# A change to a kernel

A Trainium2 kernel in raw Bass for eight cores. Each change is traced through the code before it is run; then its result is given, and at the end why.

## The inputs

From the reference program:

~~~python
kernel_name = 'mk_cond_resid_d1_seqx_r2_7c2c72'
_drawn_inputs = setup_inputs
def setup_inputs(seed: int=0):
    np.random.seed(seed)
    _w = jnp.asarray
    def _rec_inputs():
        import jax
        import jax.numpy as jnp
        _rk = jax.random.key(seed)
        x = 7.22e-05 + 1 * jax.random.normal(jax.random.fold_in(_rk, 1), (32, 512, 512), jnp.float32)
        _lenS = 512 - jax.random.randint(jax.random.fold_in(_rk, 7), (32,), 0, max(1, 512 // 4) + 1, jnp.int32)
        _lenS2 = 512 - jax.random.randint(jax.random.fold_in(_rk, 8), (32,), 0, max(1, 512 // 4) + 1, jnp.int32)
        cond_512 = 0.0061147 + 1.02565 * jax.random.normal(jax.random.fold_in(_rk, 11), (32, 256), jnp.float32)
        return (x, cond_512)
    x, cond_512 = _rec_inputs()
    def _L0_cond_setup():
        import jax, jax.numpy as jnp
        import numpy as np
        import math
        HEAD_NUM = 16
        EPS = 1e-08
        def modulated_linear(x, s, aff_w, aff_b, w, b):
            style = s @ aff_w.T + aff_b
            w_mod = w[None, :, :] * style[:, None, :]
            demod = jax.lax.rsqrt(jnp.sum(w_mod * w_mod, axis=2) + EPS)
            w_mod = w_mod * demod[:, :, None]
            return jnp.einsum('bni,boi->bno', x, w_mod) + b
        key = jax.random.key(seed)
        ks = jax.random.split(key, 6)
        B, N, F, S = (8, 512, 512, 256)
        return {'x': jax.random.normal(ks[0], (B, N, F), dtype=jnp.float32), 's': jax.random.normal(ks[1], (B, S), dtype=jnp.float32), 'k_aff_w': jax.random.normal(ks[2], (F, S), dtype=jnp.float32) * 0.02, 'k_aff_b': jnp.ones((F,), dtype=jnp.float32), 'k_w': jax.random.normal(ks[3], (F, F), dtype=jnp.float32) * 0.02, 'k_b': jnp.zeros((F,), dtype=jnp.float32), 'o_aff_w': jax.random.normal(ks[4], (F, S), dtype=jnp.float32) * 0.02, 'o_aff_b': jnp.ones((F,), dtype=jnp.float32), 'o_w': jax.random.normal(ks[5], (F, F), dtype=jnp.float32) * 0.02, 'o_b': jnp.zeros((F,), dtype=jnp.float32)}
    _L0_cond_all = _L0_cond_setup()
    _L0_cond_in = {k: v for k, v in _L0_cond_all.items() if k in ('k_aff_w', 'k_aff_b', 'k_w', 'k_b', 'o_aff_w', 'o_aff_b', 'o_w', 'o_b')}
    del _L0_cond_all
    return {'x': x, 'cond_512': cond_512, 'L0_cond_k_aff_w': _L0_cond_in['k_aff_w'], 'L0_cond_k_aff_b': _L0_cond_in['k_aff_b'], 'L0_cond_k_w': _L0_cond_in['k_w'], 'L0_cond_k_b': _L0_cond_in['k_b'], 'L0_cond_o_aff_w': _L0_cond_in['o_aff_w'], 'L0_cond_o_aff_b': _L0_cond_in['o_aff_b'], 'L0_cond_o_w': _L0_cond_in['o_w'], 'L0_cond_o_b': _L0_cond_in['o_b']}
def setup_inputs(seed=0):
    import zlib
    import numpy as np
    out = dict(_drawn_inputs(seed))
    spreads = {'L0_cond_k_aff_b': (1.0, 0.2),
     'L0_cond_k_b': (0.0, 0.1),
     'L0_cond_o_aff_b': (1.0, 0.2),
     'L0_cond_o_b': (0.0, 0.1)}
    factors = {}
    for name, (base, spread) in spreads.items():
        noise = np.random.default_rng([zlib.crc32(name.encode()), seed]).standard_normal(out[name].shape)
        drawn = base * np.exp(spread * noise) if base else spread * noise
        out[name] = jnp.asarray(drawn.astype(out[name].dtype))
    for name, factor in factors.items():
        out[name] = (out[name] * factor).astype(out[name].dtype)
    return out
~~~

## The kernel

This version passes the check below. Parts that the changes do not touch are left out, as marked.

~~~python
from contextlib import ExitStack
import concourse.bass as bass
from concourse import mybir
from concourse.alu_op_type import AluOpType as ALU
F32 = mybir.dt.float32
F32R = mybir.dt.float32r
ACT = mybir.ActivationFunctionType
AX_X = mybir.AxisListType.X
P = 128
CORES = 8
B = 32 // CORES
N, F, S = 512, 512, 256
H, D = 16, 32
C = F // P
SC = S // P
HC = H // C
G = N // P
Q = 4
QT = P // Q
PAIRS = QT // 2
OCT = QT // 8
BLK = 2 * H
NQ = B * Q
SCALE = float(D) ** -0.5
EPS = 1e-8
DMA = 16
AFF_BK, AFF_BO, BIAS_O, BIAS_KO = (C * n for n in range(4))
BIAS_K = 4 * C
COND = BIAS_K + H
PAIR_MASK = COND + SC * 32
PART = PAIR_MASK + 2
IDENT = PART + B
CONSTS = IDENT + P
HALF = P // 2
ITEMS = [("k", b, c, None) for b in range(B) for c in range(C)]
ITEMS += [("o", b, c, None) for b in range(B - 1) for c in range(C)]
ITEMS += [("o", B - 1, c, half) for half in range(2) for c in range(C)]
FIRST_O = B * C
LAST_O = FIRST_O + (B - 1) * C
ROUNDS = NQ // 2
FILLS = [[8, 9], [10, 11], [12, 13], [14, 15], [16, 17], [18, 19], [20, 21], [22, 23]]
AFTER = FILLS[-1][-1] + 1
SPLITS = {3: ("o", 0), 5: ("o", 1), 7: ("o", 2)}
HEADS = {0: [4, 5, 6, 7], 2: [8, 9], 3: [10, 11], 4: [12, 13], 5: [14, 15]}
BIASES = {3: 0, 4: 1, 6: 2}
AV_FIRST = (4, 6)
def in_other_bank(p):
    return 2 <= p < C or p >= AFTER and (p - AFTER) % 4 >= 2
def in_front(p):
    return max((o for o in range(p) if (in_other_bank(o), o % 2) == (in_other_bank(p), p % 2)), default=None)
def splits_in_front(kind, b):
    return b - 1 if kind == "k" else B - 1 + b
def place_of(c, hh):
    return C * hh + c
def build(nc, x, consts_in, turn_in, k_aff_t, k_w_t, o_aff_t, o_w_t, out):
    x_v = x.rearrange("b (c p) n -> b c p n", p=P)
    out_v = out.rearrange("b (c p) n -> b c p n", p=P)
    wk_v = k_w_t.rearrange("(c p) o -> c p o", p=P)
    with ExitStack() as ctx:
        def sb(name, shape, dtype=F32):
            return ctx.enter_context(nc.sbuf_tensor(name, shape, dtype))
        consts = sb("consts", [P, CONSTS])
        to_group = sb("to_group", [P, HC, P])
        wk = sb("wk", [P, 2, C, F], F32R)
        wo = sb("wo", [P, 2, C, F], F32R)
        style = sb("style", [P, 2, C, B])
        style_sq = sb("style_sq", [P, 2, C, 32])
        var_k = sb("var_k", [P, C, B])
        root_of_k = sb("root_of_k", [P, H, B])
        demod_k = sb("demod_k", [P, H, B])
        root_of_ko = sb("root_of_ko", [P, C, B])
        demod_ko = sb("demod_ko", [P, C, B])
        var_o = sb("var_o", [P, C, B])
        root_of_o = sb("root_of_o", [P, C, B])
        demod_o = sb("demod_o", [P, C, B])
        small = sb("small", [P, 1])
        xs = sb("xs", [P, B, C, N])
        split = sb("split", [P, 2, 2, C, N], F32R)
        ks = sb("ks", [P, G, C, P])
        kt_in = sb("kt_in", [P, H, P])
        kt = sb("kt", [P, P, H])
        kd = sb("kd", [P, G, 2 * PAIRS, BLK])
        vs = sb("vs", [P, Q * OCT, P])
        ex = sb("ex", [P, 2, 512])
        mx = sb("mx", [P, 2, 32])
        inv = sb("inv", [P, 2, 32])
        weights = sb("weights", [P, 2, 2, 512])
        pt = sb("pt", [P, 2, 2 * OCT * G // 2, P])
        ot = sb("ot", [P, 2, H, P])
        oc = sb("oc", [P, G, C, P])
        aff_o = sb("aff_o", [P, SC, F])
        rows_o = sb("rows_o", [P, F])
        prob, turned = weights[:, 0, :, :], weights[:, 1, :, :]
        wk_t = ks[:, :, :, :].rearrange("p g c t -> p g (c t)")
        wk_of = kt_in[:, :, :].rearrange("p h t -> p (h t)").rearrange("p (c f) -> p c f", c=C)
        wk_sq = ot[:, 0, :, :].rearrange("p h t -> p (h t)").rearrange("p (c f) -> p c f", c=C)
        wo_sq = ot[:, 1, :, :].rearrange("p h t -> p (h t)").rearrange("p (c f) -> p c f", c=C)
        wo_t = oc[:, :, :, :].rearrange("p g c t -> p g (c t)")
        aff_k = vs[:, :, :].rearrange("p u f -> p (u f)")[:, 0:SC * F].rearrange("p (k f) -> p k f", k=SC)
        ot_last = ot[:, (B - 1) % 2, :, :].rearrange("p h t -> p (h t)").rearrange("p (s h t) -> p s h t", s=2, h=H)
        oc_last = oc[:, :, :, :].rearrange("p g c t -> p (g c t)").rearrange("p (s g c t) -> p s g c t", s=2, g=G, c=C)
        ident = consts[:, IDENT:IDENT + P]
        cond = consts[:, COND:COND + SC * 32].rearrange("p (k b) -> p k b", k=SC)
        part = consts[:, PART:PART + B]
        pair_mask = consts[:, PAIR_MASK:PAIR_MASK + 2]
        names = """
            consts_loaded turn_loaded aff_o_loaded wo_loaded zeroed
            style_k_ps style_o_ps var_k_ps turned_k_ps var_o_ps wk_squared wo_squared wk_hi wk_lo wo_hi wo_lo
            padded parts_ps parts_out factors_k factors_ko factors_o root_k root_ko root_o split_hi split_lo proj_ps
            wk_act half_ps kt_act kt_dve oc_act proj_out kt_ready kd_landed s_ps v_ps
            max_ready shifted exp_ready sum_ready inv_ready inv_masked
            prob_ready turned pt_act pt_dve pt_pool vs_ready av_ps ot_ready x3_biased x_biased o_out stored""".split()
        s = {name: ctx.enter_context(nc.semaphore(name)) for name in names}
        def sems(name, count):
            return [ctx.enter_context(nc.semaphore(f"{name}{n}")) for n in range(count)]
        aff_k_loaded = sems("aff_k_loaded", 2)
        wk_loaded = sems("wk_loaded", C)
        x0_loaded = sems("x0_loaded", C)
        x_loaded = sems("x_loaded", B)
        kt_landed = sems("kt_landed", B)
        kt_pool = sems("kt_pool", B)
        oc_landed = sems("oc_landed", B + 1)
        oc_pool = sems("oc_pool", B + 1)
        def bank_pair(name):
            return ctx.enter_context(nc.psum_tensor(name, [P, 2, 512], F32))
        ps_p = bank_pair("ps_p")
        ps_s = bank_pair("ps_s")
        ps_v = bank_pair("ps_v")
        ps_a = bank_pair("ps_a")
        REGROUP = [(hh, g) for g in range(G) for hh in range(HC)]
        LAST_OF_SP = [REGROUP[0::3], REGROUP[0::2]]
        LAST_OF_ACT = REGROUP[1::3]
        LAST_OF_POOL = [REGROUP[2::3], REGROUP[1::2]]
        def by_group(tile):
            return tile.rearrange("p (g t) -> p g t", g=G)
        def half_of(tile, half):
            return by_group(tile)[:, :, HALF * half:HALF * half + HALF]
        def k_rows(b):
            return oc if b == 2 else ks
        OF_POOL = REGROUP[4::2]
        OF_SP = [hg for hg in REGROUP if hg not in OF_POOL]
        K_SP, K_POOL = REGROUP[0::2], REGROUP[1::2]
        def kt_dma(eng, b, hh, g):
            dst = kt_in[32 * g:32 * g + 32, C * hh:C * hh + C, :]
            return eng.dma_start(dst, k_rows(b)[32 * hh:32 * hh + 32, g, :, :])
        def kd_dma(eng, r, g):
            rows, k = slice(32 * g, 32 * g + 32), 2 * r % Q
            return eng.dma_start(kd[rows, g, :, :].rearrange("p n f -> p (n f)"),
                                 kt[rows, QT * k:QT * k + 2 * QT, :].rearrange("p t h -> p (t h)"))
        def oc_dma(eng, b, hh, g):
            return eng.dma_start(oc[32 * hh:32 * hh + 32, g, :, :], ot[32 * g:32 * g + 32, b % 2, HC * hh:HC * hh + HC, :])
        def oc_last_dma(eng, half, hh, g):
            return eng.dma_start(oc_last[32 * hh:32 * hh + 32, half, g, :, :],
                                 ot_last[32 * g:32 * g + 32, half, HC * hh:HC * hh + HC, :])
        def operand(kind, b, i, half):
            if kind == "k":
                return xs[:, b, i, :]
            return oc[:, :, i, :] if half is None else oc_last[:, half, :, i, :]
        def bank_of(p):
            return (ps_a if in_other_bank(p) else ps_p)[:, p % 2, :]
        def late_bank(p):
            return (ps_v if p < 2 else ps_s)[:, p % 2, :]
        block = ctx.enter_context(nc.Block())
        @block.sync
        def _(sp):
            def load():
                affine = k_aff_t.rearrange("(k p) i -> p k i", p=P)
                sp.dma_start(aff_k[:, :, 0:F // 2], affine[:, :, 0:F // 2]).then_inc(aff_k_loaded[0], DMA)
                sp.dma_start(consts[:, :], consts_in).then_inc(s["consts_loaded"], DMA)
                for c in range(2):
                    sp.dma_start(wk_t[:, c, :], wk_v[c]).then_inc(wk_loaded[c], DMA)
                    sp.dma_start(xs[:, 0, c, :], x_v[0, c]).then_inc(x0_loaded[c], DMA)
                sp.dma_start(aff_k[:, :, F // 2:F], affine[:, :, F // 2:F]).then_inc(aff_k_loaded[1], DMA)
                for c in range(2, C):
                    sp.dma_start(wk_t[:, c, :], wk_v[c]).then_inc(wk_loaded[c], DMA)
                for c in range(2, C):
                    sp.dma_start(xs[:, 0, c, :], x_v[0, c]).then_inc(x0_loaded[c], DMA)
                sp.dma_start(to_group[:, :, :], turn_in).then_inc(s["turn_loaded"], DMA)
                sp.dma_start(xs[:, 1, :, :], x_v[1].rearrange("c p n -> p c n")).then_inc(x_loaded[1], DMA)
                sp.dma_start(wo_t[:, :, :], o_w_t.rearrange("(c p) o -> p c o", p=P)).then_inc(s["wo_loaded"], DMA)
                sp.dma_start(aff_o[:, :, :], o_aff_t.rearrange("(k p) i -> p k i", p=P)).then_inc(s["aff_o_loaded"], DMA)
            def load_x(b):
                sp.dma_start(xs[:, b, :, :], x_v[b].rearrange("c p n -> p c n")).then_inc(x_loaded[b], DMA)
            def regroup_k(b, part):
                sp.wait_ge(s["proj_out"], C * b)
                if b > 1:
                    sp.wait_ge(s["kt_ready"], Q * (b - 1))
                for hh, g in K_SP[4 * part:4 * part + 4]:
                    kt_dma(sp, b, hh, g).then_inc(kt_landed[b], DMA)
            def diagonal(r):
                if r < 2:
                    sp.wait_ge(s["kt_dve"], C)
                else:
                    sp.wait_ge(s["kt_ready"], 2 * r - 2)
                if r == 0:
                    sp.wait_ge(s["zeroed"], 1)
                else:
                    sp.wait_ge(s["s_ps"], r)
                for g in range(G):
                    kd_dma(sp, r, g).then_inc(s["kd_landed"], DMA)
            def regroup_out(b, part):
                sp.wait_ge(s["ot_ready"], Q * b + Q)
                if b == 0:
                    sp.wait_ge(kt_landed[2], len(K_SP) * DMA)
                    sp.wait_ge(kt_pool[2], len(K_POOL) * DMA)
                else:
                    sp.wait_ge(s["split_lo"], C * (B - 1 + b))
                for hh, g in OF_SP[part]:
                    oc_dma(sp, b, hh, g).then_inc(oc_landed[b], DMA)
            def regroup_last(half):
                sp.wait_ge(s["ot_ready"], NQ - 2 + 2 * half)
                if half == 0:
                    sp.wait_ge(s["split_lo"], C * (2 * B - 2))
                for hh, g in LAST_OF_SP[half]:
                    oc_last_dma(sp, half, hh, g).then_inc(oc_landed[B - 1 + half], DMA)
            def store(b, c):
                done = C * b + c + 1 if b < B - 1 else C * B + c + 1
                sp.wait_ge(s["o_out"], done)
                sp.dma_start(out_v[b, c], xs[:, b, c, :]).then_inc(s["stored"], DMA)
            load()
            sp.wait_ge(s["proj_ps"], C)
            load_x(2)
            diagonal(0)
            load_x(3)
            diagonal(1)
            for part in range(2):
                regroup_k(1, part)
            diagonal(2)
            regroup_k(2, 0)
            diagonal(3)
            regroup_k(2, 1)
            regroup_out(0, slice(0, 4))
            diagonal(4)
            regroup_out(0, slice(4, 10))
            diagonal(5)
            for part in range(2):
                regroup_k(3, part)
            regroup_out(1, slice(0, 5))
            diagonal(6)
            regroup_out(1, slice(5, 10))
            diagonal(7)
            for c in range(C):
                store(0, c)
            regroup_out(2, slice(0, 10))
            for c in range(2):
                store(1, c)
            regroup_last(0)
            regroup_last(1)
            for c in range(2, C):
                store(1, c)
            for b in range(2, B):
                for c in range(C):
                    store(b, c)
            sp.wait_ge(s["stored"], B * C * DMA)
        @block.tensor
        def _(pe):
            def warm_up(bank, count):
                pe.wait_ge(s["padded"], 2)
                zeros = ex[:, 0, 0:2 * P]
                for _ in range(count):
                    nc.tensor.matmul(bank[:, 0:2 * P], zeros[:, 0:P], zeros, start=True, stop=True)
            def style_k(bank, half):
                if half == 0:
                    pe.wait_ge(s["consts_loaded"], DMA)
                pe.wait_ge(aff_k_loaded[half], DMA)
                for c in range(2 * half, 2 * half + 2):
                    for k in range(SC):
                        last = nc.tensor.matmul(bank[:, B * c:B * c + B], aff_k[:, k, P * c:P * c + P],
                                                cond[:, k, 0:B], start=(k == 0), stop=(k == SC - 1))
                last.then_inc(s["style_k_ps"], 1)
            def style_o(bank):
                pe.wait_ge(s["kt_act"], C)
                pe.wait_ge(s["aff_o_loaded"], DMA)
                for c in range(C):
                    for k in range(SC):
                        last = nc.tensor.matmul(bank[:, B * c:B * c + B], aff_o[:, k, P * c:P * c + P],
                                                cond[:, k, 0:B], start=(k == 0), stop=(k == SC - 1))
                last.then_inc(s["style_o_ps"], 1)
            def partial_rows(bank, chunks, columns, rows):
                for k in range(chunks):
                    last = nc.tensor.matmul(bank[32 * k:32 * k + 32, :], columns[:, k, :], rows[:, k, :],
                                            start=True, stop=True)
                last.then_inc(s["parts_ps"], 1)
            def sum_parts(n, chunks, rows, bank, done):
                pe.wait_ge(s["parts_out"], n)
                used = slice(0, 32 * chunks)
                for c in range(C):
                    last = nc.tensor.matmul(bank[:, B * c:B * c + B], rows[used, P * c:P * c + P], part[used, :],
                                            start=True, stop=True)
                last.then_inc(s[done], 1)
            def turn_variance(bank):
                pe.wait_ge(s["turn_loaded"], DMA)
                pe.wait_ge(s["factors_k"], 5)
                for hh in range(HC):
                    last = nc.tensor.matmul(bank[:, C * B * hh:C * B * hh + C * B], to_group[:, hh, :],
                                            var_k[:, :, :].rearrange("p c b -> p (c b)"), start=True, stop=True)
                last.then_inc(s["turned_k_ps"], 1)
            def bank_free(p):
                o = in_front(p)
                if p in (AFTER + 2, AFTER + 3):
                    pe.wait_ge(s["ot_ready"], NQ - 2 + p % 2 + 1)
                elif o < C:
                    pe.wait_ge(s["kt_act"], o + 1)
                elif o < FIRST_O:
                    pe.wait_ge(s["proj_out"], o - C + 1)
                else:
                    pe.wait_ge(s["o_out"], o - FIRST_O + 1)
            def first_keys(p, half):
                bank = bank_of(p) if half == 0 else late_bank(p)
                for hh in range(HC):
                    for i in range(2 * half, 2 * half + 2):
                        if p == 0 and hh == 0:
                            pe.wait_ge(s["wk_act"], i + 1)
                            pe.wait_ge(x0_loaded[i], DMA)
                        for g in range(G):
                            last = nc.tensor.matmul(bank[32 * g:32 * g + 32, P * hh:P * hh + P],
                                                    wk_of[:, i, P * p + D * hh:P * p + D * hh + D],
                                                    xs[:, 0, i, P * g:P * g + P], start=(i % 2 == 0), stop=(i % 2 == 1))
                last.then_inc(s["half_ps" if half == 0 else "proj_ps"], 1)
            def projection(p):
                kind, b, c, half = ITEMS[p]
                w, w_lo = (wk, s["wk_lo"]) if kind == "k" else (wo, s["wo_lo"])
                n = splits_in_front(kind, b)
                bank = bank_of(p)
                if half is not None:
                    bank = bank[:, 0:G * HALF]
                operands = C * n + (C if half else 0)
                bank_free(p)
                for i in range(C):
                    if c == 0:
                        pe.wait_ge(s["split_lo"], operands + i + 1)
                        if n in (0, B - 1):
                            pe.wait_ge(w_lo, i + 1)
                    for a, d in ((0, 0), (0, 1), (1, 0)):
                        moving = split[:, n % 2, d, i, :]
                        if half is not None:
                            moving = half_of(moving, half)
                        last = nc.tensor.matmul(bank, w[:, a, i, P * c:P * c + P], moving,
                                                start=(i == 0 and a == d), stop=(i == C - 1 and a == 1))
                last.then_inc(s["proj_ps"], 1)
            def scores(r):
                pe.wait_ge(s["kd_landed"], (r + 1) * G * DMA)
                if r > 0:
                    pe.wait_ge(s["shifted"], 2 * r)
                for q in (2 * r, 2 * r + 1):
                    for u in range(OCT):
                        for pair in range(4):
                            tok = QT * (q % Q) + 8 * u + 2 * pair
                            column = 64 * (OCT * (q % 2) + u)
                            for half in range(2):
                                rows = slice(64 * half, 64 * half + 64)
                                last = nc.tensor.matmul(
                                    ps_s[32 * pair:32 * pair + 32, half, column:column + 64],
                                    kt[rows, tok:tok + 2, :].rearrange("p t h -> p (t h)"),
                                    kd[rows, 2 * half:2 * half + 2, PAIRS * (q % 2) + 4 * u + pair, :],
                                    start=True, stop=True)
                last.then_inc(s["s_ps"], 1)
            def values(q):
                k = q % Q
                if q >= 2:
                    pe.wait_ge(s["vs_ready"], q - 1)
                for u in range(OCT):
                    tok = QT * k + 8 * u
                    last = nc.tensor.transpose(ps_v[:, q % 2, P * u:P * u + P],
                                               kt[:, tok:tok + 8, :].rearrange("p t h -> p (t h)"), ident)
                last.then_inc(s["v_ps"], 1)
            def attention(r):
                pe.wait_ge(s["vs_ready"], 2 * r + 2)
                pe.wait_ge(s["pt_act"], 2 * r + 2)
                pe.wait_ge(s["pt_dve"], 2 * r + 2)
                pe.wait_ge(s["pt_pool"], 2 * r + 2)
                if r > 0:
                    pe.wait_ge(s["ot_ready"], 2 * r)
                elif r == 0:
                    pe.wait_ge(s["factors_o"], 3)
                for q in (2 * r, 2 * r + 1):
                    for u in range(OCT):
                        n = OCT * (q % 2) + u
                        for g in range(G):
                            for half in range(2):
                                rows = slice(64 * half, 64 * half + 64)
                                last = nc.tensor.matmul(
                                    ps_a[32 * g:32 * g + 32, half, 64 * n:64 * n + 64],
                                    vs[rows, OCT * (q % Q) + u, 32 * g:32 * g + 32],
                                    pt[rows, g // 2, 2 * n + g % 2, 64 * half:64 * half + 64],
                                    start=True, stop=True)
                last.then_inc(s["av_ps"], 1)
            warm_up(ps_s[:, 1, :], 4)
            style_k(ps_v[:, 0, :], 0)
            warm_up(ps_s[:, 1, :], 9)
            first_keys(0, 0)
            style_k(ps_v[:, 0, :], 1)
            first_keys(1, 0)
            pe.wait_ge(s["factors_k"], 4)
            pe.wait_ge(s["wk_squared"], C)
            partial_rows(ps_v[:, 1, :], C, style_sq[:, 0, :, :], wk_sq)
            first_keys(2, 0)
            sum_parts(1, C, ex[:, 0, :], ps_s[:, 0, :], "var_k_ps")
            first_keys(3, 0)
            turn_variance(ps_s[:, 1, :])
            first_keys(0, 1)
            first_keys(1, 1)
            first_keys(2, 1)
            pe.wait_ge(s["factors_k"], 9)
            first_keys(3, 1)
            style_o(ps_a[:, 0, :])
            projection(C)
            projection(C + 1)
            pe.wait_ge(s["factors_o"], 2)
            pe.wait_ge(s["wo_squared"], C)
            partial_rows(ps_a[:, 1, :], C, style_sq[:, 1, :, :], wo_sq)
            projection(C + 2)
            sum_parts(2, C, rows_o[:, :], ps_a[:, 0, :], "var_o_ps")
            projection(C + 3)
            for r in range(ROUNDS):
                scores(r)
                values(2 * r)
                values(2 * r + 1)
                if r in AV_FIRST:
                    attention(r - 1)
                projection(FILLS[r][0])
                if r > 0 and r not in AV_FIRST:
                    attention(r - 1)
                for p in FILLS[r][1:]:
                    projection(p)
            attention(ROUNDS - 1)
            for p in range(AFTER, len(ITEMS)):
                projection(p)
        @block.scalar
        def _(act):
            def weight_high(w, w_t, i, done):
                nc.scalar.activation(w[:, 0, i, :], w_t[:, i, :], ACT.Copy).then_inc(s[done], 1)
            def scale_wk(i):
                act.wait_ge(wk_loaded[i], DMA)
                act.wait_ge(s["factors_k"], 1 + i // 2 * 2)
                nc.scalar.activation(wk_of[:, i, :], wk_t[:, i, :], ACT.Copy,
                                     scale=style[:, 0, i, 0:1]).then_inc(s["wk_act"], 1)
            def split_high(kind, b, i, half=None):
                dst = split[:, splits_in_front(kind, b) % 2, 0, i, :]
                if kind == "o":
                    dst = by_group(dst) if half is None else half_of(dst, half)
                nc.scalar.activation(dst, operand(kind, b, i, half), ACT.Copy,
                                     scale=style[:, "ko".index(kind), i, b:b + 1]).then_inc(s["split_hi"], 1)
            def slot_free(kind, b):
                n = splits_in_front(kind, b)
                if n >= 2:
                    act.wait_ge(s["proj_ps"], C * n)
            def split_x(b, i):
                if i == 0:
                    slot_free("k", b)
                    act.wait_ge(x_loaded[b], DMA)
                split_high("k", b, i)
            def split_out(b, i):
                if i == 0:
                    slot_free("o", b)
                    act.wait_ge(oc_landed[b], len(OF_SP) * DMA)
                    act.wait_ge(oc_pool[b], len(OF_POOL) * DMA)
                split_high("o", b, i)
            def split_last_out(half):
                b = B - 1
                if half == 0:
                    slot_free("o", b)
                act.wait_ge(oc_landed[b + half], len(LAST_OF_SP[half]) * DMA)
                act.wait_ge(oc_pool[B - 1 + half], len(LAST_OF_POOL[half]) * DMA)
                if half == 0:
                    act.wait_ge(s["oc_act"], len(LAST_OF_ACT) * DMA)
                for i in range(C):
                    split_high("o", b, i, half)
            def first_keys_out(p):
                _, b, c, _ = ITEMS[p]
                act.wait_ge(s["half_ps"], p + 1)
                for hh in range(HC):
                    n = place_of(c, hh)
                    last = nc.scalar.activation(kt[:, :, n], bank_of(p)[:, P * hh:P * hh + P], ACT.Identity,
                                                bias=consts[:, BIAS_K + n:BIAS_K + n + 1],
                                                scale=demod_k[:, n, b:b + 1])
                last.then_inc(s["kt_act"], 1)
            def regroup_last():
                act.wait_ge(s["ot_ready"], NQ - 2)
                act.wait_ge(s["split_lo"], C * (2 * B - 2))
                for hh, g in LAST_OF_ACT:
                    oc_last_dma(act, 0, hh, g).then_inc(s["oc_act"], DMA)
            def project_out(p):
# ... lines 484 to 491 left out
                elif b == 3 and c == 0:
                    act.wait_ge(kt_landed[1], len(K_SP) * DMA)
                    act.wait_ge(kt_pool[1], len(K_POOL) * DMA)
                nc.scalar.activation(k_rows(b)[:, :, c, :], by_group(bank_of(p)), ACT.Identity,
                                     bias=consts[:, BIAS_KO + c:BIAS_KO + c + 1],
                                     scale=demod_ko[:, c, b:b + 1]).then_inc(s["proj_out"], 1)
            def add_bias(b, c):
                rows = xs[:, b, c, :]
                if b == 0:
                    act.wait_ge(s["proj_ps"], C)
                else:
                    act.wait_ge(s["split_lo"], C * b)
                nc.scalar.activation(rows, rows, ACT.Identity,
                                     bias=consts[:, BIAS_O + c:BIAS_O + c + 1]).then_inc(s["x_biased"], 1)
            def load_sqrt():
                act.wait_ge(s["padded"], 1)
                nc.scalar.activation(small[:, :], small[:, :], ACT.Sqrt)
            def load_exp():
                nc.scalar.activation(small[:, :], consts[:, BIAS_O:BIAS_O + 1], ACT.Exp)
            def parts_out(n, bank, rows):
                act.wait_ge(s["parts_ps"], n)
                nc.scalar.activation(rows, bank, ACT.Copy).then_inc(s["parts_out"], 1)
            def exps(q):
                act.wait_ge(s["shifted"], q + 1)
                nc.scalar.activation(ex[:, q % 2, :], ex[:, q % 2, :], ACT.Exp, scale=SCALE).then_inc(s["exp_ready"], 1)
            def spread(q):
                act.wait_ge(s["turned"], q + 1)
                if q == 0:
                    act.wait_ge(s["zeroed"], 2)
                if q >= 2:
                    act.wait_ge(s["av_ps"], q // 2)
                for pair in range(2):
                    rows = slice(32 * pair, 32 * pair + 32)
                    last = nc.scalar.activation(
                        pt[rows, q % 2, :, 32 * pair:32 * pair + 32],
                        turned[rows, q % 2, :].rearrange("p (n f) -> p n f", f=32), ACT.Copy)
                last.then_inc(s["pt_act"], 1)
            def values_out(q):
                k = q % Q
                act.wait_ge(s["v_ps"], q + 1)
                if q >= Q:
                    act.wait_ge(s["av_ps"], q // 2 - 1)
                nc.scalar.activation(vs[:, OCT * k:OCT * k + OCT, :],
                                     ps_v[:, q % 2, :].rearrange("p (u f) -> p u f", u=OCT),
                                     ACT.Copy).then_inc(s["vs_ready"], 1)
            def attention_out(r, half):
                b, k = divmod(2 * r, Q)
# ... lines 539 to 542 left out
                if b < B - 1:
                    dst = ot[:, b % 2, :, QT * k:QT * k + 2 * QT]
                else:
                    dst = ot_last[:, k // 2, :, :]
                nc.scalar.activation(dst.rearrange("p h (n e t) -> p e n t h", e=2, t=4)[:, half, :, :, :],
# ... lines 548 to 584 left out
            for r in range(ROUNDS):
# ... lines 586 to 601 left out
                if r in BIASES:
                    for c in range(C if r == 3 else 2):
                        add_bias(BIASES[r], c)
                if FILLS[r][1] < FIRST_O:
# ... lines 606 to 620 left out
        def _(dve):
            def weight_low(w, w_t, i, high, done):
                dve.wait_ge(s[high], i + 1)
                nc.vector.tensor_tensor(w[:, 1, i, :], w_t[:, i, :], w[:, 0, i, :].bitcast(F32),
                                        ALU.subtract).then_inc(s[done], 1)
            def split_low(kind, b, i, half=None):
                n = splits_in_front(kind, b)
                high, low = split[:, n % 2, 0, i, :], split[:, n % 2, 1, i, :]
                if kind == "o":
                    high, low = (by_group(t) if half is None else half_of(t, half) for t in (high, low))
                dve.wait_ge(s["split_hi"], C * n + (C if half else 0) + i + 1)
                nc.vector.scalar_tensor_tensor(out=low, in0=operand(kind, b, i, half),
                                               scalar=style[:, "ko".index(kind), i, b:b + 1], in1=high.bitcast(F32),
                                               op0=ALU.mult, op1=ALU.subtract).then_inc(s["split_lo"], 1)
            def styles(m, bank, chunks, done, n):
                bias = consts[:, (AFF_BK, AFF_BO)[m]:(AFF_BK, AFF_BO)[m] + C]
                cols = slice(B * chunks.start, B * chunks.stop)
                nc.vector.tensor_tensor(style[:, m, chunks, :], bank[:, cols].rearrange("p (c b) -> p c b", b=B),
                                        bias[:, chunks].unsqueeze(2).to_broadcast([P, chunks.stop - chunks.start, B]),
                                        ALU.add).then_inc(s[done], 1)
                dve.wait_ge(s[done], n)
                nc.vector.tensor_tensor(style_sq[:, m, chunks, 0:B], style[:, m, chunks, :], style[:, m, chunks, :],
                                        ALU.mult).then_inc(s[done], 1)
            def add_eps(var, bank, ready, done):
                dve.wait_ge(s[ready], 1)
                nc.vector.tensor_scalar(var, bank[:, 0:C * B].rearrange("p (c b) -> p c b", c=C),
                                        EPS, None, ALU.add).then_inc(s[done], 1)
            def inverse_root(var, tmp, res, root, done, n):
                dve.wait_ge(s[root], 1)
                nc.vector.reciprocal(res, tmp).then_inc(s[done], 1)
                dve.wait_ge(s[done], n + 1)
                nc.vector.tensor_tensor(tmp, res, res, ALU.mult).then_inc(s[done], 1)
                dve.wait_ge(s[done], n + 2)
                nc.vector.scalar_tensor_tensor(out=tmp, in0=tmp, scalar=-0.5, in1=var,
                                               op0=ALU.mult, op1=ALU.mult).then_inc(s[done], 1)
                dve.wait_ge(s[done], n + 3)
                nc.vector.scalar_tensor_tensor(out=res, in0=tmp, scalar=1.5, in1=res,
                                               op0=ALU.add, op1=ALU.mult).then_inc(s[done], 1)
            def first_keys_out(p):
                _, b, c, _ = ITEMS[p]
                dve.wait_ge(s["proj_ps"], p + 1)
                dve.wait_ge(s["kt_act"], p + 1)
                for hh in range(HC):
                    n = place_of(c, hh)
                    last = nc.vector.scalar_tensor_tensor(out=kt[:, :, n], in0=late_bank(p)[:, P * hh:P * hh + P],
                                                          scalar=demod_k[:, n, b:b + 1], in1=kt[:, :, n],
                                                          op0=ALU.mult, op1=ALU.add)
                last.then_inc(s["kt_dve"], 1)
            def by_token(tile):
                return tile.rearrange("p (n j) -> p n j", j=H)
            def across(columns):
                return columns.unsqueeze(2).to_broadcast([P, 32, H])
            def maxima(q):
                r = q % 2
                dve.wait_ge(s["s_ps"], q // 2 + 1)
                nc.vector.tensor_reduce(mx[:, r, :], by_token(ps_s[:, r, :]), AX_X, ALU.max).then_inc(s["max_ready"], 1)
            def shift(q):
                r = q % 2
                if q >= 2:
                    dve.wait_ge(s["prob_ready"], q - 1)
                dve.wait_ge(s["max_ready"], q + 1)
                nc.vector.tensor_tensor(by_token(ex[:, r, :]), by_token(ps_s[:, r, :]), across(mx[:, r, :]),
                                        ALU.subtract).then_inc(s["shifted"], 1)
            def sums(q):
                r = q % 2
                dve.wait_ge(s["exp_ready"], q + 1)
                nc.vector.tensor_reduce(mx[:, r, :], by_token(ex[:, r, :]), AX_X, ALU.add).then_inc(s["sum_ready"], 1)
            def inverses(q):
                r = q % 2
                dve.wait_ge(s["sum_ready"], q + 1)
                nc.vector.reciprocal(inv[:, r, :], mx[:, r, :]).then_inc(s["inv_ready"], 1)
            def mask_inverses(q):
                pairs = inv[:, q % 2, :].rearrange("p (n t) -> p n t", t=2)
                dve.wait_ge(s["inv_ready"], q + 1)
                nc.vector.tensor_tensor(pairs, pairs, pair_mask.unsqueeze(1).to_broadcast([P, 16, 2]),
                                        ALU.mult).then_inc(s["inv_masked"], 1)
            def turn(q):
                r = q % 2
                dve.wait_ge(s["prob_ready"], q + 1)
                if q >= 2:
                    dve.wait_ge(s["pt_act"], q - 1)
                    dve.wait_ge(s["pt_pool"], q - 1)
                nc.vector.transpose(turned[:, r, :], prob[:, r, :]).then_inc(s["turned"], 1)
            def spread(q):
                dve.wait_ge(s["turned"], q + 1)
                if q == 0:
                    dve.wait_ge(s["zeroed"], 2)
                if q >= 2:
                    dve.wait_ge(s["av_ps"], q // 2)
                rows = slice(32 * 2, 32 * 2 + 32)
                nc.vector.tensor_copy(
                    pt[rows, q % 2, :, 32 * 2:32 * 2 + 32],
                    turned[rows, q % 2, :].rearrange("p (n f) -> p n f", f=32)).then_inc(s["pt_dve"], 1)
            def finish(p):
                _, b, c, half = ITEMS[p]
                rows = xs[:, b, c, :]
                bank = bank_of(p)
                if half is not None:
                    rows, bank = half_of(rows, half), by_group(bank[:, 0:G * HALF])
                dve.wait_ge(s["proj_ps"], p + 1)
                if b == B - 1:
                    dve.wait_ge(s["x3_biased"], c + 1)
                else:
                    dve.wait_ge(s["x_biased"], C * b + c + 1)
                nc.vector.scalar_tensor_tensor(out=rows, in0=bank, scalar=demod_o[:, c, b:b + 1], in1=rows,
# ... lines 726 to 731 left out
            for half in range(2):
                dve.wait_ge(s["style_k_ps"], half + 1)
                styles(0, ps_v[:, 0, :], slice(2 * half, 2 * half + 2), "factors_k", 2 * half + 1)
            add_eps(var_k[:, :, :], ps_s[:, 0, :], "var_k_ps", "factors_k")
            for i in range(2):
# ... lines 737 to 747 left out
            dve.wait_ge(s["style_o_ps"], 1)
            styles(1, ps_a[:, 0, :], slice(0, C), "factors_o", 1)
            for i in range(C):
                split_low("k", 2, i)
# ... lines 752 to 756 left out
            for r in range(ROUNDS):
# ... lines 758 to 767 left out
                if r == 0:
                    for i in range(2):
                        split_low("k", B - 1, i)
                if r > 0 and r - 1 not in SPLITS and FILLS[r - 1][1] >= FIRST_O:
                    finish(FILLS[r - 1][1])
                sums(q0)
# ... lines 774 to 800 left out
        def _(pool):
            def square(w_t, w_sq, i, done):
                nc.gpsimd.tensor_tensor(w_sq[:, i, :], w_t[:, i, :], w_t[:, i, :], ALU.mult).then_inc(s[done], 1)
            def normalize(q):
                r = q % 2
                pool.wait_ge(s["inv_masked"], q + 1)
                if q >= 2:
                    pool.wait_ge(s["turned"], q - 1)
                nc.gpsimd.tensor_tensor(prob[:, r, :].rearrange("p (n j) -> p n j", j=H),
                                        ex[:, r, :].rearrange("p (n j) -> p n j", j=H),
                                        inv[:, r, :].unsqueeze(2).to_broadcast([P, 32, H]),
                                        ALU.mult).then_inc(s["prob_ready"], 1)
            def spread(q):
                pool.wait_ge(s["prob_ready"], q // 2 * 2 + 2)
                pool.wait_ge(s["turned"], q + 1)
                if q >= 2:
                    pool.wait_ge(s["av_ps"], q // 2)
                rows = slice(32 * 3, 32 * 3 + 32)
                nc.gpsimd.tensor_copy(
                    pt[rows, q % 2, :, 32 * 3:32 * 3 + 32],
                    turned[rows, q % 2, :].rearrange("p (n f) -> p n f", f=32)).then_inc(s["pt_pool"], 1)
            def regroup_k(b):
                pool.wait_ge(s["proj_out"], C * b)
                if b > 1:
                    pool.wait_ge(s["kt_ready"], Q * (b - 1))
                for hh, g in K_POOL:
                    kt_dma(pool, b, hh, g).then_inc(kt_pool[b], DMA)
            def heads_together(q):
                b, k = divmod(q, Q)
                if k == 0:
                    pool.wait_ge(kt_landed[b], len(K_SP) * DMA)
                    pool.wait_ge(kt_pool[b], len(K_POOL) * DMA)
                pool.wait_ge(s["v_ps"], q - Q + 1)
                nc.gpsimd.tensor_copy(kt[:, QT * k:QT * k + QT, :],
                                      kt_in[:, :, QT * k:QT * k + QT].rearrange("p h t -> p t h")
                                      ).then_inc(s["kt_ready"], 1)
            def regroup_out(b):
                pool.wait_ge(s["ot_ready"], Q * b + Q)
                if b == 0:
                    pool.wait_ge(kt_landed[2], len(K_SP) * DMA)
                    pool.wait_ge(kt_pool[2], len(K_POOL) * DMA)
                else:
                    pool.wait_ge(s["split_lo"], C * (B - 1 + b))
                for hh, g in OF_POOL:
                    oc_dma(pool, b, hh, g).then_inc(oc_pool[b], DMA)
            def regroup_last(half):
                pool.wait_ge(s["ot_ready"], NQ - 2 + 2 * half)
                if half == 0:
                    pool.wait_ge(s["split_lo"], C * (2 * B - 2))
                for hh, g in LAST_OF_POOL[half]:
                    oc_last_dma(pool, half, hh, g).then_inc(oc_pool[B - 1 + half], DMA)
            def add_bias(b, c):
                rows = xs[:, b, c, :]
                pool.wait_ge(s["split_lo"], C * b)
                nc.gpsimd.tensor_tensor(rows, rows, consts[:, BIAS_O + c:BIAS_O + c + 1].to_broadcast([P, N]),
                                        ALU.add).then_inc(s["x3_biased"], 1)
            nc.gpsimd.memset(kd[:, :, :, :], 0.0).then_inc(s["zeroed"], 1)
            for i in range(C):
                pool.wait_ge(wk_loaded[i], DMA)
                square(wk_t, wk_sq, i, "wk_squared")
            nc.gpsimd.memset(pt[:, :, :, :], 0.0).then_inc(s["zeroed"], 1)
            pool.wait_ge(s["wo_loaded"], DMA)
            pool.wait_ge(s["wk_lo"], C)
            for i in range(C):
                square(wo_t, wo_sq, i, "wo_squared")
            regroup_k(1)
            for r in range(ROUNDS):
                if r > 0:
                    pool.wait_ge(s["pt_pool"], 2 * r)
                normalize(2 * r)
                normalize(2 * r + 1)
                spread(2 * r)
                spread(2 * r + 1)
                pool.wait_ge(s["pt_pool"], 2 * r + 2)
                for q in HEADS.get(r, []):
                    heads_together(q)
                if r in (1, 3):
                    regroup_k(r // 2 + 2)
                if r in (2, 4, 6):
                    regroup_out(r // 2 - 1)
            for half in range(2):
                regroup_last(half)
            for c in range(C):
                add_bias(B - 1, c)
def kernel(x, cond_512, L0_cond_k_aff_w, L0_cond_k_aff_b, L0_cond_k_w, L0_cond_k_b,
           L0_cond_o_aff_w, L0_cond_o_aff_b, L0_cond_o_w, L0_cond_o_b):
    import numpy as np
    import concourse.bacc as bacc
    from concourse.bass_utils import run_bass_kernel_spmd
    def columns(v):
        return np.asarray(v).reshape(-1, P).T
    token = np.arange(P)[:, None] % BLK // H
    pair_mask = (token == np.arange(2)[None, :]).astype(np.float32)
    part = (np.arange(P)[:, None] % 32 == np.arange(B)[None, :]).astype(np.float32)
    row = np.arange(P)[:, None]
    to_group = np.stack([(row == D * hh + np.arange(P)[None, :] % D) for hh in range(HC)], axis=1).astype(np.float32)
    bias_k = np.tile(np.asarray(L0_cond_k_b).reshape(C, HC, D).transpose(2, 1, 0).reshape(D, H), (G, 1))
    x, cond = np.asarray(x), np.asarray(cond_512)
    shared = {
        "turn": np.ascontiguousarray(to_group),
        "k_aff_t": np.ascontiguousarray(np.asarray(L0_cond_k_aff_w).T),
        "k_w_t": np.ascontiguousarray(np.asarray(L0_cond_k_w).T),
        "o_aff_t": np.ascontiguousarray(np.asarray(L0_cond_o_aff_w).T),
        "o_w_t": np.ascontiguousarray(np.asarray(L0_cond_o_w).T),
    }
    per_core = []
    for core in range(CORES):
        own = slice(B * core, B * core + B)
        cond_t = np.zeros((P, SC, 32), np.float32)
        cond_t[:, :, 0:B] = cond[own].T.reshape(SC, P, B).transpose(1, 0, 2)
        consts = np.concatenate([columns(L0_cond_k_aff_b), columns(L0_cond_o_aff_b), columns(L0_cond_o_b),
                                 columns(L0_cond_k_b), bias_k, cond_t.reshape(P, -1), pair_mask, part, np.eye(P, dtype=np.float32)], axis=1)
        per_core.append({"x": np.ascontiguousarray(x[own].transpose(0, 2, 1)),
                         "consts": np.ascontiguousarray(consts), **shared})
    nc = bacc.Bacc("TRN2", target_bir_lowering=False, num_devices=CORES)
    args = [nc.dram_tensor(f"in_{name}", a.shape, F32, kind="ExternalInput").ap() for name, a in per_core[0].items()]
    out = nc.dram_tensor("out", (B, F, N), F32, kind="ExternalOutput").ap()
    build(nc, *args, out)
    got = run_bass_kernel_spmd(nc, [{f"in_{k}": a for k, a in one.items()} for one in per_core],
                               core_ids=list(range(CORES)))
    return np.concatenate([got.results[c]["out"].transpose(0, 2, 1) for c in range(CORES)])
~~~

## The check

Each version is built for the chip and then run in the instruction-level simulator with its race detector on. The run must end, and the outputs must be finite and agree with the reference within bounds. A version can fail by a data race, a semaphore race, a deadlock, NaN or inf, wrong values, a read of memory that it has not written, or a refusal by the build. The simulator fills memory that was never written with NaN and refuses most reads of bytes that still belong to an earlier tile.

## Change 1, to the kernel above

~~~diff
--- before.py
+++ after.py
@@ -42,6 +42,8 @@
 AFTER = FILLS[-1][-1] + 1
 SPLITS = {3: ("o", 0), 5: ("o", 1), 7: ("o", 2)}
 HEADS = {0: [4, 5, 6, 7], 2: [8, 9], 3: [10, 11], 4: [12, 13], 5: [14, 15]}
+HEADS_FIRST = (0, 4)
+HEADS_DONE = {0: 2, 4: 10}
 BIASES = {3: 0, 4: 1, 6: 2}
 AV_FIRST = (4, 6)
 def in_other_bank(p):
@@ -139,7 +141,8 @@
             return oc if b == 2 else ks
         OF_POOL = REGROUP[4::2]
         OF_SP = [hg for hg in REGROUP if hg not in OF_POOL]
-        K_SP, K_POOL = REGROUP[0::2], REGROUP[1::2]
+        K_SP = REGROUP[0::3][:5]
+        K_POOL = [hg for hg in REGROUP if hg not in K_SP]
         def kt_dma(eng, b, hh, g):
             dst = kt_in[32 * g:32 * g + 32, C * hh:C * hh + C, :]
             return eng.dma_start(dst, k_rows(b)[32 * hh:32 * hh + 32, g, :, :])
@@ -229,15 +232,14 @@
             regroup_k(2, 0)
             diagonal(3)
             regroup_k(2, 1)
-            regroup_out(0, slice(0, 4))
             diagonal(4)
-            regroup_out(0, slice(4, 10))
+            regroup_out(0, slice(0, 10))
             diagonal(5)
             for part in range(2):
                 regroup_k(3, part)
-            regroup_out(1, slice(0, 5))
+            regroup_out(1, slice(0, 3))
             diagonal(6)
-            regroup_out(1, slice(5, 10))
+            regroup_out(1, slice(3, 10))
             diagonal(7)
             for c in range(C):
                 store(0, c)
@@ -365,15 +367,15 @@
                                                kt[:, tok:tok + 8, :].rearrange("p t h -> p (t h)"), ident)
                 last.then_inc(s["v_ps"], 1)
             def attention(r):
-                pe.wait_ge(s["vs_ready"], 2 * r + 2)
-                pe.wait_ge(s["pt_act"], 2 * r + 2)
-                pe.wait_ge(s["pt_dve"], 2 * r + 2)
-                pe.wait_ge(s["pt_pool"], 2 * r + 2)
                 if r > 0:
                     pe.wait_ge(s["ot_ready"], 2 * r)
                 elif r == 0:
                     pe.wait_ge(s["factors_o"], 3)
                 for q in (2 * r, 2 * r + 1):
+                    pe.wait_ge(s["vs_ready"], q + 1)
+                    pe.wait_ge(s["pt_act"], q + 1)
+                    pe.wait_ge(s["pt_dve"], q + 1)
+                    pe.wait_ge(s["pt_pool"], q + 1)
                     for u in range(OCT):
                         n = OCT * (q % 2) + u
                         for g in range(G):
@@ -403,8 +405,8 @@
             first_keys(2, 1)
             pe.wait_ge(s["factors_k"], 9)
             first_keys(3, 1)
+            projection(C)
             style_o(ps_a[:, 0, :])
-            projection(C)
             projection(C + 1)
             pe.wait_ge(s["factors_o"], 2)
             pe.wait_ge(s["wo_squared"], C)
@@ -870,9 +872,14 @@
                 normalize(2 * r)
                 normalize(2 * r + 1)
                 spread(2 * r)
+                if r in HEADS_FIRST:
+                    pool.wait_ge(s["pt_pool"], 2 * r + 1)
+                    for q in HEADS[r][:2]:
+                        heads_together(q)
+                    pool.wait_ge(s["kt_ready"], HEADS_DONE[r])
                 spread(2 * r + 1)
                 pool.wait_ge(s["pt_pool"], 2 * r + 2)
-                for q in HEADS.get(r, []):
+                for q in HEADS.get(r, [])[2 if r in HEADS_FIRST else 0:]:
                     heads_together(q)
                 if r in (1, 3):
                     regroup_k(r // 2 + 2)
~~~

### Trace

1. The hunks, in order.
 - Hunk 1 adds `HEADS_FIRST` and `HEADS_DONE`, which Pool uses with `kt_ready`.
 - Hunk 2 resplits the `kt_in` transfers: `K_SP`, `K_POOL`, semaphores `kt_landed[b]`, `kt_pool[b]`.
 - Hunk 3 moves SP's first four `regroup_out(0)` transfers behind `diagonal(4)` and cuts `regroup_out(1)` at 3 instead of 5 (`oc`, `oc_landed`).
 - Hunk 4 moves four waits of `attention` inside the `q` loop, with `q + 1` in place of `2 * r + 2` (`vs`, `pt`, `ps_a`).
 - Hunk 5 puts `projection(C)` before `style_o` (`ps_p`, `ps_a`, `split`).
 - Hunk 6 puts two `heads_together` calls between Pool's `spread(2 * r)` and `spread(2 * r + 1)` in rounds 0 and 4 (`kt`, `kt_in`, `pt`).

2. Hunk 2, counts. `REGROUP` has 16 entries. `REGROUP[0::3][:5]` is indices 0, 3, 6, 9, 12, so `K_SP` has 5 and `K_POOL` 11, which cover all 16 once. SP's `regroup_k` parts take `K_SP[0:4]` and `K_SP[4:8]`: 4 and 1. Every printed waiter uses `len(K_SP) * DMA` = 80 and `len(K_POOL) * DMA` = 176, the full totals. The Trainium skill's DMA page says only the full increment means that all data landed; these waits ask for exactly that. Lines 484 to 491 are partly unseen, but the printed ones use the same `len` forms. The counts agree.

3. Hunk 3, coverage. `OF_POOL = REGROUP[4::2]` has 6 entries, so `OF_SP` has 10. `slice(0, 10)` covers it for b = 0; `slice(0, 3)` and `slice(3, 10)` cover it for b = 1. `split_out` waits for `len(OF_SP) * DMA`, still met.
 Can the later place block SP? `diagonal(4)` needs `kt_ready` 6 and `s_ps` 4. `kt_ready` reaches 4 in Pool round 0 and 6 with heads 8 and 9 in round 2; those need `kt_landed[2]`, issued by SP before `diagonal(4)`. `s_ps` 4 is `scores(3)`. PE work ahead of it is projections up to 13 and `attention(1)`, none of which reads `oc` as an o operand: the o items begin at 16, in `FILLS[4]`. No cycle.

4. Hunk 5. `projection(4)` uses `ps_p[:, 0, :]`, since `in_other_bank(4)` is false; `in_front(4)` is 0, so `kt_act` 1 is awaited. `style_o` keeps its own waits, `kt_act` at C and `aff_o_loaded`. Does `projection(4)` need something that waits on `style_o`? It needs `split_lo` 1 to 4 (k, b = 1, n = 0) and `wk_lo`. On DVE, `split_low("k", 2, i)` follows the `style_o_ps` wait; its `split_hi` count is `4 * 1 + i + 1`, so the n = 0 splits are counted earlier and belong to unprinted lines 737 to 747. No printed line shows a cycle. `style_o` into `ps_a[:, 0, :]` does not touch the bank of `projection(4)`.

5. Hunk 6, progress. Round 0: heads 4 and 5 wait for `kt_landed[1]` 80, `kt_pool[1]` 176 and `v_ps` 1 and 2. Pool's `regroup_k(1)` stands before the loop; SP's follows `diagonal(1)`, which needs `s_ps` 1. `values(0)` and `values(1)` follow `scores(0)` and need nothing from `spread(1)`. `HEADS_DONE[0] = 2` is reached by those two.
 Round 4: `kt_ready` is 4 + 2 + 2 = 8 beforehand and heads 12 and 13 make 10, matching `HEADS_DONE[4]`. They need `kt_landed[3]`, issued after `diagonal(5)`, which needs `kt_ready` 8 (round 3) and `s_ps` 5 (`scores(4)`). It advances.

6. Hunk 6, bytes. Heads 4 and 5 write `kt` tokens 0 to 63. `scores(0)` and `values(0..1)` read those, and `v_ps` comes from later PE instructions; matmuls complete in program order by the Trainium skill's TensorE page. `diagonal(1)` reads tokens `QT * 2` to 127. They are disjoint.

7. Hunk 4. What does `q` index on the softmax side, and what on the attention side? `scores(r)` covers both token quarters `2 * r` and `2 * r + 1` and writes
 `ps_s[32 * pair:32 * pair + 32, half, column:column + 64]` with `column = 64 * (OCT * (q % 2) + u)`.
 The bank is `half`, which selects groups by `kd[rows, 2 * half:2 * half + 2, ...]`; the token quarter is in the column. `maxima(q)` then reads `ps_s[:, q % 2, :]`. So on the softmax side `q % 2` is the pair of groups, and the two softmax steps of a round each hold both token quarters.

8. `spread(q)` writes `pt[rows, q % 2, :, ...]`: all 16 positions of the third dimension (`2*OCT*G//2` = 16), for group pair `q % 2`. `attention` reads
 `pt[rows, g // 2, 2 * n + g % 2, 64 * half:64 * half + 64]`
 for `g` 0 to 3. For a single token quarter it therefore reads both `pt[:, 0]` and `pt[:, 1]`.

9. Round trip, `attention(0)` with q = 0: waits are `factors_o` 3, `vs_ready` 1, `pt_act` 1, `pt_dve` 1, `pt_pool` 1. Those counts cover `spread(0)` only, which wrote `pt[:, 0]`. At g = 2, u = 0, half = 1 the matmul reads `pt[64:128, 1, 0, 64:128]`. Pool's `spread(1)` writes `pt[96:128, 1, :, 96:128]`, within that block; DVE's writes `pt[64:96, 1, :, 64:96]`; ACT's writes rows and columns 0 to 63, read at half = 0. Only at q = 1 are counts of 2 awaited, after these reads were issued.

10. Does another wait of PE order `spread(1)` before them? `attention(0)` runs in round 1 after `scores(1)`, `values(2)`, `values(3)` and `projection(10)`. `scores(1)` waits for `kd_landed` of `diagonal(1)` (`kt_dve`, `s_ps` 1) and `shifted` 2. `values(3)` waits for `vs_ready` 2. `projection(10)` has c = 2, so only `bank_free`, a `proj_out` wait. None descends from Pool's `pt_pool` 2: after `spread(1)` Pool's next increments are `kt_ready` 3 and 4, first awaited at `diagonal(2)` with `kt_ready` 2, which hunk 6 has made reachable ahead of `spread(1)`. For ACT and DVE the round bodies are partly left out, so the Pool writer alone settles it.

11. Which way can it fall? Pool now performs heads 4 and 5, and their DMA waits, between `spread(0)` and `spread(1)`, so the gap between `pt_pool` 1 and 2 is wide. Read early, the bytes are zeros of `memset(pt)`, hence finite but incomplete. In a late round they are the previous round's weights. The reverse order, `spread` over bytes still being read, is guarded by `av_ps`.
 The `vs` wait is sound per quarter: `vs[rows, OCT * (q % Q) + u, ...]` is one `values_out(q)`.

12. Weighing. Hunks 2, 3, 5 and 6 close on the printed lines. Hunk 4 leaves PE reads of `pt[:, 1]` unordered with Pool's `spread(2 * r + 1)`, already in round 0, on every schedule as far as ordering goes. Wrong values could result too, but a race detector should report the unordered pair first. The forecast is a data race on `pt`.

Verdict before the run: it fails with a data race (chance of passing: 3 in 100).

### Result

The version failed with a data race.

~~~text
RaceCondition: Single-core race (core 0)
READ(pt) without proper synchronization with prior op WRITE(pt) which is Activation instruction #60, but this READ is only synchronized with Activation instructions through #59.
Prior Instruction I-2312 : ACT Activation wait:S[turned]>=2 out=[dt.float32@pt_set+2048:[[4096, 32], [128, 16], [1, 32]]] in=[dt.float32@weights_set+1536:[[2048, 32], [1, 512]], 0, 1, 0] func=ActivationFunctionType.Copy 
Current Instruction I-824 :  PE Matmult out=[dt.float32@ps_a_set+65536:[[1024, 32], [1, 64]]] in=[dt.float32@pt_set+2048:[[4096, 64], [1, 64]], dt.float32@vs_set+64:[[2048, 64], [1, 32]]] start_tensor_calc=True stop_tensor_calc=True tile_size=(64, 32) tile_position=(0, 64) 
~~~

## Trying a fix

Steps 8 and 9 found it. PE I-824 reads `pt[0:64, 1, 0, 0:64]` for `g` 2; ACT I-2312, of `spread(1)`, is #60, beyond #59. This repair matches each `pt` count to its group pair; running pairs outermost keeps the early start, with all `vs` awaited first.

~~~diff
--- before.py
+++ after.py
@@ -372,12 +372,12 @@
                 elif r == 0:
                     pe.wait_ge(s["factors_o"], 3)
-                for q in (2 * r, 2 * r + 1):
-                    pe.wait_ge(s["vs_ready"], q + 1)
-                    pe.wait_ge(s["pt_act"], q + 1)
-                    pe.wait_ge(s["pt_dve"], q + 1)
-                    pe.wait_ge(s["pt_pool"], q + 1)
-                    for u in range(OCT):
+                pe.wait_ge(s["vs_ready"], 2 * r + 2)
+                for pair in range(2):
+                    pe.wait_ge(s["pt_act"], 2 * r + pair + 1)
+                    pe.wait_ge(s["pt_dve"], 2 * r + pair + 1)
+                    pe.wait_ge(s["pt_pool"], 2 * r + pair + 1)
+                    for q, u in [(q, u) for q in (2 * r, 2 * r + 1) for u in range(OCT)]:
                         n = OCT * (q % 2) + u
-                        for g in range(G):
+                        for g in range(2 * pair, 2 * pair + 2):
                             for half in range(2):
                                 rows = slice(64 * half, 64 * half + 64)
~~~

Pair 0 now reads only `pt[:, 0]`, covered by count `2 * r + 1`, and pair 1 only `pt[:, 1]`, covered by `2 * r + 2`. Both quarters of `vs` are awaited first. The same 64 blocks of `ps_a` are written once, and `av_ps` still follows the last matmul. The remaining risk is a second fault in later rounds, such as the moved heads of round 4 or the left-out lines, but the printed orders close, so a pass is likely. Chance of passing: 90 in 100.

The patched version passed the check.

The patched version passed; it was not run on a chip. The patch cures the fault: each group pair's reads wait for the `spread` that fills them. PE can still start on the first pair before `spread(2 * r + 1)`, and `vs_ready` is again awaited at `2 * r + 2`. Hunks 2, 3, 5 and 6 passed together, none tested alone.

## Why change 1 failed

The rule, from the code and the message: a read must be ordered after another engine's writes that fill its slice, by its own wait or by another chain of waits. Before the change, `attention` waited for all three `pt` counts at `2 * r + 2`, covering both pairs, ahead of every read. Hunk 4 asked only for `2 * r + 1` ahead of the first token quarter, whose reads for `g` 2 and 3 take `pt[:, 1]`, which `spread(2 * r + 1)` fills. A chip could be harmed too: the Trainium skill's architecture page calls unsynchronised access by independent engines a real hazard. No run here shows whether a chip would read stale zeros.

The trace in hindsight. The forecast was right. Steps 7 to 9 decided it.

Step 10 has a false statement: `kt_ready` 3 and 4 are "first awaited at `diagonal(2)` with `kt_ready` 2". `diagonal(2)` needs only 2; in SP's order `regroup_k(2, 0)` is the first to ask for 4, and Pool's own `regroup_k(2)` in round 1 asks for 4 as well.

Step 10 also says "the Pool writer alone settles it", while the message names ACT's write and the half = 0 read. That Pool's write was unordered as well is likely, but the message does not name it. That step rested partly on left-out lines, `project_out` among them.

The failing run settles the ACT write that step 10 left open.

To carry over. When a wait is moved inside a loop and its count is tied to the loop index, check that the index selects the same slice of the buffer in the writer as in the reader; here `q` was a pair of groups in `spread` and a token quarter in `attention`.
